# A change to a kernel

A Trainium2 kernel in raw Bass. Each change is traced through the code before it is run; then its result is given, and at the end why.

## The inputs

From the reference program:

~~~python
kernel_name = 'mk_conv_seq_d2_conv_nhwc384_r4_8acd6d'
~~~

The reference program's inputs, by name, type and shape:

~~~text
x: float32 [16, 16, 16, 96]
L0_conv_n1_g: float32 [96]
L0_conv_n1_b: float32 [96]
L0_conv_w_in: float32 [96, 192]
L0_conv_b_in: float32 [192]
L0_conv_k_conv: float32 [3, 3, 1, 192]
L0_conv_on_g: float32 [192]
L0_conv_on_b: float32 [192]
L0_conv_w_out: float32 [192, 96]
L0_conv_b_out: float32 [96]
L0_conv_n2_g: float32 [96]
L0_conv_n2_b: float32 [96]
L0_conv_w1: float32 [96, 384]
L0_conv_b1: float32 [384]
L0_conv_w2: float32 [384, 96]
L0_conv_b2: float32 [96]
L1_conv_norm1_scale: float32 [96]
L1_conv_norm1_bias: float32 [96]
L1_conv_Wu: float32 [96, 96]
L1_conv_bu: float32 [96]
L1_conv_Wg: float32 [96, 96]
L1_conv_bg: float32 [96]
L1_conv_A: float32 [96, 96]
L1_conv_norm2_scale: float32 [96]
L1_conv_norm2_bias: float32 [96]
L1_conv_mlp_w1: float32 [96, 384]
L1_conv_mlp_b1: float32 [384]
L1_conv_mlp_w2: float32 [384, 96]
L1_conv_mlp_b2: float32 [96]
~~~

## The kernel

This version passes the check below. Parts that the changes do not touch are left out, as marked.

~~~python
from contextlib import ExitStack
import concourse.bass as bass
from concourse import mybir
F32 = mybir.dt.float32
F32R = mybir.dt.float32r
ALU = mybir.AluOpType
ACT = mybir.ActivationFunctionType
IMAGES, SIDE, D = 16, 16, 96
INNER, HIDDEN, STEPS = 2 * D, 4 * D, 8
DECAY, GAIN = 0.6, 0.4
P = 128
TOKENS = SIDE * SIDE
TILES = IMAGES // 2
TILE = 2 * TOKENS
CHUNKS = TILE // P
HB = INNER - P
HJ = HIDDEN // P
ROW = SIDE + 2
IMG = (SIDE + 1) * ROW
BANK = 512
AT_A = BANK - IMG
AT_B = ROW + 2
TAPS = [(dy, dx) for dy in (-1, 0, 1) for dx in (-1, 0, 1)]
# ... lines 24 to 26 left out
T_BANK = 0
V_BANK = 6
# ... lines 29 to 31 left out
WO_COPIES = 5
L1_COPIES = 8
L1_HIGH = 4
COLS = (["n1_g", "n1_b", "b_inA", "b_inB"] + [f"kA{t}" for t in range(9)] + [f"kB{t}" for t in range(9)]
        + ["on_gA", "on_gB", "on_bA", "on_bB", "n2_g", "n2_b", "b1_0", "b1_1", "b1_2",
# ... lines 37 to 43 stand in the diff
def peeled(i, k):
    return isinstance(i, int) and i == k
def is_last(t):
    return peeled(t, TILES - 1)
def wait(engine, sem, count):
    if not isinstance(count, int) or count > 0:
        engine.wait_ge(sem, count)
def build(nc, x, cols_d, rows_d, w0_d, w1_d, mix_d, ident_d, out):
    x_d = x.rearrange("(t i p) f -> t p i f", i=2, p=P)
    out_d = out.rearrange("(t i p) f -> t p i f", i=2, p=P)
    with ExitStack() as ctx:
        def sb(name, cols, dt=F32, rows=P):
            return ctx.enter_context(nc.sbuf_tensor(name, [rows, cols], dt))
# ... lines 57 to 60 left out
        bank = {b: ctx.enter_context(nc.psum_tensor(f"bank{b}", [P, 512], F32)) for b in (0, 1, 4, 5)}
        bank[2], bank[3] = pA[:, 0:BANK], pA[:, BANK:2 * BANK]
        bank[6], bank[7] = pM[:, 0:BANK], pM[:, BANK:2 * BANK]
        pB = bank[1]
        cols = sb("cols", len(COLS))
        rows = sb("rows", 3 * D)
        w0 = sb("w0", 1248)
        w1 = sb("w1", 960)
        mix = sb("mix", 2 * TOKENS)
# ... lines 70 to 75 stand in the diff
            ("wi_h", 384), ("w1_h", 384), ("m1_h", 384), ("ug_h", 2 * D)))
        wi_l, w1_l, m1_l, ug_l = (sb(n, c, F32R) for n, c in (
            ("wi_l", 384), ("w1_l", 384), ("m1_l", 384), ("ug_l", 2 * D)))
        woA_f, woB_f = sb("woA_f", D), sb("woB_f", D)
        woA, woBB = sb("woA", D), sb("woBB", 2 * D)
        woB0, woB1 = woBB[:, 0:D], woBB[:, D:2 * D]
        a_half, lhs_ug, lhs_m1 = sb("a_half", D), sb("lhs_ug", D), sb("lhs_m1", D)
        bias = sb("bias", 16)
        brow, brow_p, wo_mean = sb("brow", D), sb("brow_p", D), sb("wo_mean", D)
        B = {n: bias[:, k:k + 1] for k, n in enumerate(
            ["b1_0", "b1_1", "b1_2", "m1_0", "m1_1", "m1_2", "u", "g", "u_neg_half", "g_half"])}
        def col(name, n=P):
            k = COLS.index(name)
            return cols[0:n, k:k + 1]
        x_all = sb("x_all", TILES * CHUNKS * D)
        st1, var1, rs1 = sb("st1", 12), sb("var1", 4), sb("rs1", 4)
# ... lines 92 to 100 left out
        cA = [sb(f"cA{k}", (2 * SIDE + 1) * SIDE) for k in range(2)]
        cB = [sb(f"cB{k}", TOKENS) for k in range(2)]
        local = sb("local", 2 * 2 * INNER)
        mixed = sb("mixed", 2 * 2 * INNER)
        mcA, mcB = sb("mcA", TILE), sb("mcB", TOKENS)
        xb, x2 = sb("xb", CHUNKS * D), sb("x2", CHUNKS * D)
        hid = sb("hid", HJ * TILE)
# ... lines 108 to 111 left out
        hid1 = sb("hid1", HJ * TILE)
        s = {n: sem(n) for n in (
# ... lines 114 to 120 stand in the diff
            "bn2_step", "var2_ready", "ln2_step", "xn2_ready", "x2b_ready", "tr2_done", "x2_split", "x2_lo",
            "hid_psum", "gelu_done", "w2_done", "x3_ready",
# ... lines 123 to 129 left out
        def half(h):
            return slice(h * TOKENS, (h + 1) * TOKENS)
        def rec(k, h):
            return bank[REC_BANK[2 * h + k % 2]][0:D, 0:TOKENS]
        def run(engine, body0, body1, turn, head=lambda i: None):
            for i in range(-2, 3):
                body0(i)
            for i in range(3, TILES - 2):
                body0(i)
            for i in range(TILES - 2, TILES + 1):
# ... lines 140 to 144 left out
            for i in range(3, TILES - 2):
                body1(i)
            for i in range(TILES - 2, TILES + 2):
                body1(i)
        def ln2_bank(t):
            return bank[1 if t >= TILES - 2 else 0]
        def w_out_bank(t):
            return bank[1 if t >= TILES - 1 else 0]
# ... lines 153 to 159 left out
            return v[0:D, :].rearrange("c (i p a) -> c i a p", i=2, a=2)
        def scan_psum():
# ... lines 162 to 167 stand in the diff
            shifted = (p_home(c)[:, atA:atA + (2 * SIDE + 1) * ROW], pB[:, atB:atB + SIDE * ROW])
            return [(acc[c % 2][:, :].rearrange("c (r w) -> c r w", w=SIDE),
                     src.rearrange("c (r w) -> c r w", w=ROW)[:, :, 0:SIDE])
                    for acc, src in zip((cA, cB), shifted)]
        def image(p, at):
            return p[:, at:at + SIDE * ROW].rearrange("c (r w) -> c r w", w=ROW)[:, :, 0:SIDE]
        @block.sync
        def _(sp):
# ... lines 176 to 186 left out
            sp.dma_start(w1[:, :], w1_d).then_inc(s["w1_loaded"], 16)
            for t in range(3, TILES):
                load_x(t)
            for t in range(TILES):
                sp.wait_ge(s["y_ready"], t + 1)
                sp.dma_start(out_d[t], y[:, :].rearrange("p (i f) -> p i f", i=2)).then_inc(s["y_stored"], 16)
            sp.wait_ge(s["y_stored"], 16 * TILES)
        @block.gpsimd
        def _(pool):
            pool.memset(ones[:, :], 1.0).then_inc(s["ones_set"], 1)
# ... lines 197 to 202 left out
            ones_row = ones[D:D + 1, :].unsqueeze(1).broadcast_to([1, CHUNKS, P])
            for k, (row, op) in enumerate(((xh1, ALU.mult), (xl1, ALU.subtract))):
# ... lines 205 to 210 left out
            def inverse_std(rs, var, step):
                pool.tensor_tensor(rs[:, :], var[:, :], power[:, :], ALU.pow).then_inc(step, 1)
            def minus_mean(ng, st, step):
                pool.tensor_tensor(ng[:, :], st[:, 1:12:3], minus[:, :], ALU.mult).then_inc(step, 1)
            def normalize(xn, v, ng, rs, ready):
                for k in range(CHUNKS):
                    pool.tensor_scalar(xn[:, k * D:(k + 1) * D], v[:, k * D:(k + 1) * D], ng[:, k:k + 1],
                                       rs[:, k:k + 1], ALU.add, ALU.mult).then_inc(ready, 1)
            def add_row(res, v, row, ready):
# ... lines 220 to 225 stand in the diff
                for lhs, name in ((lhs_ug, "s3"), (lhs_m1, "s4")):
                    pool.tensor_scalar(lhs[0:D, :], ident[0:D, 0:D], -1.0 / D, col(name, D), ALU.add, ALU.mult)\
                        .then_inc(s["lhs1_ready"], 1)
# ... lines 229 to 232 left out
            def setup_w_out():
                pool.wait_ge(s["wo_copied"], WO_COPIES)
                pool.wait_ge(s["rows_loaded"], 16)
                pool.tensor_tensor(brow[:, :], brow_p[:, :], rows[:, 0:D], ALU.add).then_inc(s["brow_ready"], 1)
                pool.wait_ge(s["onb_ready"], 4)
                for k, (res, v, lo, hi) in enumerate(((woA, woA_f, 0, P), (woB0, woB_f, 0, HB),
                                                      (woB1, woB_f, HB, P))):
                    wait(pool, s["wo_ready"], k)
                    pool.tensor_tensor(res[lo:hi, :], v[lo:hi, :], wo_mean[lo:hi, :], ALU.add)\
                        .then_inc(s["wo_ready"], 1)
                pool.wait_ge(s["wo_ready"], 3)
            def setup2():
                for count, low, v, high in ((3, ug_l, ug_f, ug_h), (4, m1_l, m1_f, m1_h)):
                    pool.wait_ge(s["prep_high"], count)
                    pool.tensor_tensor(low[0:D, :], v[0:D, :], high[0:D, :].bitcast(F32), ALU.subtract)\
# ... lines 248 to 253 stand in the diff
                    split_low(xl1, xc1, xh1).then_inc(s["x1_lo"], 1)
                if tile_known(g):
                    pool.wait_ge(s["x2_split"], 2 * g + 2)
                    wait(pool, s["hid_psum"], 3 * g)
# ... lines 258 to 267 stand in the diff
                    pool.wait_ge(s["varm_ready"], m + 1)
# ... lines 269 to 275 stand in the diff
                    inverse_std(rs2, var2, s["ln2_step"])
                    wait(pool, s["tr2_done"], m)
# ... lines 278 to 280 left out
                if tile_known(c):
                    pool.wait_ge(s["x_loaded"], 16 * c + 16)
                    if peeled(i, 0):
                        setup_w_out()
# ... lines 285 to 287 left out
            def ln3_std(n):
                if tile_known(n):
                    pool.wait_ge(s["var3_ready"], n + 1)
                    wait(pool, s["xn3_ready"], 4 * n)
                    inverse_std(rs3, var3, s["ln3_step"])
# ... lines 293 to 298 left out
            def head(i):
                if i == TILES - 2:
                    ln3_std(0)
                if i == TILES - 1:
                    ln3_std(1)
            def turn():
                body0(TILES + 1)
# ... lines 306 to 308 left out
            def body1(i):
                n, c, m = i + 2, i, i - 1
                if tile_known(m):
                    pool.wait_ge(s["var4_ready"], m + 1)
                    wait(pool, s["xn4_ready"], 4 * m)
                    inverse_std(rs4, var4, s["ln4_step"])
# ... lines 315 to 322 left out
        def _(act):
            act.dma_start(cols[:, :], cols_d).then_inc(s["cols_loaded"], 16)
            act.dma_start(ident[:, :], ident_d).then_inc(s["ident_loaded"], 16)
            act.dma_start(rows[:, :], rows_d.broadcast_to([P, 3 * D])).then_inc(s["rows_loaded"], 16)
            def split_high(xc, xh, src, done):
                act.activation(xc, src, ACT.Copy).then_inc(done, 1)
                act.activation(xh, src, ACT.Copy).then_inc(done, 1)
            def w0s(name, n=P):
                return w0[0:n, W0[name][0]:W0[name][1]]
            def setup_on():
                act.wait_ge(s["cols_loaded"], 16)
                act.wait_ge(s["ones_set"], 1)
                for res, name in ((onbA, "on_bA"), (onbB, "on_bB")):
                    act.activation(res[:, :], ones[:, :], ACT.Copy, scale=col(name)).then_inc(s["onb_ready"], 1)
                act.wait_ge(s["w0_loaded"], 16)
                for res, w, name in ((woA_f, "w_outA", "on_gA"), (woB_f, "w_outB", "on_gB")):
                    act.activation(res[:, :], w0s(w), ACT.Copy, scale=col(name)).then_inc(s["onb_ready"], 1)
            def setup_w1():
                act.wait_ge(s["w0_rest_loaded"], 16)
                act.activation(w1_f[0:D, :], w0s("w1", D), ACT.Copy, scale=col("n2_g", D)).then_inc(s["w1_high"], 1)
                act.wait_ge(s["w1_high"], 1)
# ... lines 344 to 354 stand in the diff
                act.activation(a_half[0:D, :], w1[0:D, W1["A"][0]:W1["A"][1]], ACT.Copy, scale=0.5)\
# ... lines 356 to 370 stand in the diff
                    act.activation(B[name][0:D], B[source][0:D], ACT.Copy, scale=scale)\
                       .then_inc(s["prep_high"], 1)
                act.activation(ug_h[0:D, :], ug_f[0:D, :], ACT.Copy).then_inc(s["prep_high"], 1)
                act.activation(m1_h[0:D, :], m1_f[0:D, :], ACT.Copy).then_inc(s["prep_high"], 1)
            def gelu0(g, banks, parts=range(HJ)):
                if 0 in parts:
                    wait(act, s["w2_done"], g)
                for j in parts:
                    act.wait_ge(s["hid_psum"], 3 * g + j + 1)
                    act.activation(hid[:, j * TILE:(j + 1) * TILE], bank[banks[j]][:, :], ACT.Gelu,
                                   bias=B[f"b1_{j}"]).then_inc(s["gelu_done"], 1)
            def split3(f):
                if tile_known(f):
# ... lines 384 to 386 left out
                    act.activation(xh3[0:D, :], bank[T_BANK][0:D, :], ACT.Copy).then_inc(s["x3_split"], 1)
            def normalize1(n):
                if not tile_known(n):
                    return
                act.wait_ge(s["ln1_step"], n + 1)
                act.wait_ge(s["x_loaded"], 16 * n + 16)
                wait(act, s["trx_done"], n)
                xt = x_tile(n)
                for k in range(CHUNKS):
                    act.activation(xn1[:, k * D:(k + 1) * D], xt[:, k * D:(k + 1) * D], ACT.Copy,
                                   scale=rs1[:, k:k + 1]).then_inc(s["xn1_ready"], 1)
            def first_taps(f, groups=(0, 1)):
                if not tile_known(f):
                    return
# ... lines 401 to 406 stand in the diff
            def body0(i):
                n, f, m, g = i + 2, i + 1, i - 1, i - 2
                if tile_known(m):
                    for k in range(2):
                        if k == 0:
                            act.wait_ge(s["cT_done"], 2 * m + 2)
                            wait(act, s["mix_done"], 2 * m)
                        act.activation(local[:, k * 384:(k + 1) * 384], bank[4 + k][:, 0:384],
# ... lines 415 to 421 stand in the diff
                    if peeled(f, 0):
# ... lines 423 to 428 stand in the diff
                    wait(act, s["hid_psum"], 3 * g)
                    split_high(xc2[0:D, :], xh2[0:D, :], ln2_bank(g)[0:D, :], s["x2_split"])
                if tile_known(m):
                    wait(act, s["mtr_done"], m)
                    wait(act, s["varm_ready"], m)
                    for a in range(2):
# ... lines 435 to 440 stand in the diff
                    act.activation(mcA[:, :], bank[4][:, :], ACT.Copy).then_inc(s["mc_ready"], 1)
                    act.activation(mcB[:, :], bank[5][:, 0:TOKENS], ACT.Copy).then_inc(s["mc_ready"], 1)
# ... lines 443 to 470 stand in the diff
            def evac_gu(c):
                if tile_known(c):
# ... lines 473 to 475 left out
                    act.activation(th[c % 2][0:D, :], bank[g_bank][0:D, :], ACT.Tanh, bias=B["g_half"][0:D],
                                   scale=0.5).then_inc(s["gu_ready"], 1)
                    act.wait_ge(s["gu_psum"], 2 * c + 2)
                    act.activation(nu[c % 2][0:D, :], bank[u_bank][0:D, :], ACT.Identity,
                                   bias=B["u_neg_half"][0:D], scale=-0.5).then_inc(s["gu_ready"], 1)
            def scale_rows(xn, v, rs, ready):
                for k in range(CHUNKS):
                    act.activation(xn[:, k * D:(k + 1) * D], v[:, k * D:(k + 1) * D], ACT.Copy,
                                   scale=rs[:, k:k + 1]).then_inc(ready, 1)
# ... lines 485 to 496 left out
            def turn():
                body0(TILES + 1)
                split3(1)
                gelu0(TILES - 1, M1_BANK)
                act.preload_act_table(ACT.Gelu_apprx_tanh)
            def body1(i):
                f, c, m, g = i + 1, i, i - 1, i - 2
                def gelu(j):
                    if tile_known(g):
# ... lines 506 to 508 left out
                        act.activation(hid1[:, j * TILE:(j + 1) * TILE], bank[M1_BANK[j]][:, :],
                                       ACT.Gelu_apprx_tanh, bias=B[f"m1_{j}"]).then_inc(s["gelu1_done"], 1)
# ... lines 511 to 517 left out
                if tile_known(m):
# ... lines 519 to 521 left out
                    act.activation(xh4[0:D, :], bank[T_BANK][0:D, :], ACT.Copy).then_inc(s["x4_split"], 1)
# ... lines 523 to 525 left out
        def _(dve):
            def pairs(v):
                return [v[:, 2 * a * D:2 * (a + 1) * D].rearrange("p (j c) -> p c j", j=2) for a in range(2)]
            def stats(st, var, sources, width, eps, step, ready, t, between=lambda a: None):
# ... lines 530 to 534 left out
                dve.tensor_scalar(var[:, :], st[:, 2:12:3], 1.0 / width, eps, ALU.mult, ALU.add).then_inc(ready, 1)
            def setup_p():
                for p in (bank[2], bank[3], pB, bank[6], bank[7]):
                    dve.memset(p[:, :], 0.0).then_inc(s["p_zero"], 1)
            def setup_lhs():
                dve.wait_ge(s["cols_loaded"], 16)
                dve.wait_ge(s["ident_loaded"], 16)
                dve.tensor_scalar(lhs_w[0:D, 0:D], ident[0:D, 0:D], -1.0 / D, col("n1_g", D),
                                  ALU.add, ALU.mult).then_inc(s["lhs_ready"], 1)
                dve.tensor_copy(lhs_w[0:D, D:D + 1], col("n1_b", D)).then_inc(s["lhs_ready"], 1)
                dve.wait_ge(s["pads_zero"], 2)
                dve.tensor_copy(lhs_bA[:, D:D + 1], col("b_inA")).then_inc(s["lhs_ready"], 1)
                dve.tensor_copy(lhs_bB[:, D:D + 1], col("b_inB")).then_inc(s["lhs_ready"], 1)
            def setup_w_in():
                dve.wait_ge(s["lhs_psum"], 1)
                dve.tensor_copy(wi_h[0:D + 1, :], bank[5][0:D + 1, 0:384]).then_inc(s["wi_ready"], 1)
                dve.wait_ge(s["wi_ready"], 1)
                dve.tensor_tensor(wi_l[0:D + 1, :], bank[5][0:D + 1, 0:384],
                                  wi_h[0:D + 1, :].bitcast(F32), ALU.subtract).then_inc(s["wi_ready"], 1)
                dve.wait_ge(s["x1_split"], 2)
# ... lines 555 to 576 left out
            def head(i):
                if i == TILES - 2:
                    ln3_stats(0)
                if i == TILES - 1:
                    ln3_stats(1)
            def body0(i):
                n, c, m, e = i + 2, i, i - 1, i - 3
                def tap(k, groups=(0, 1)):
# ... lines 585 to 595 stand in the diff
                    setup_p()
                if peeled(i, -1):
                    setup_lhs()
                    setup_w_in()
                def ln1_stats(between=lambda grp: None):
                    dve.wait_ge(s["x_loaded"], 16 * n + 16)
                    wait(dve, s["ln1_step"], n)
                    stats(st1, var1, pairs(x_tile(n)), D, EPS0, s["bn1_step"], s["var1_ready"], n, between)
                if tile_known(n) and not peeled(i, 0):
                    ln1_stats(lambda grp: tap(1, [grp]))
# ... lines 606 to 611 left out
                if peeled(i, TILES):
# ... lines 613 to 617 left out
                def mixed_stats(a):
                    if tile_known(m):
# ... lines 620 to 622 left out
                        dve.bn_stats(stm[:, 6 * a:6 * a + 6],
                                     mixed[:, a * 2 * INNER:(a + 1) * 2 * INNER].rearrange("p (j c) -> p c j", j=2))\
# ... lines 625 to 629 left out
                if tile_known(m):
                    dve.wait_ge(s["bnm_step"], 2 * m + 2)
                    dve.tensor_scalar(varm[:, :], stm[:, 2:12:3], 1.0 / INNER, EPS0, ALU.mult, ALU.add)\
# ... lines 633 to 635 left out
                if peeled(i, TILES):
                    first_h(0)
                if tile_known(m):
# ... lines 639 to 643 left out
                    for k in range(CHUNKS):
                        at = 2 * (k % 2) + k // 2
                        dve.scalar_tensor_tensor(out=x2[:, k * D:(k + 1) * D], in0=w_out_bank(m)[:, k * D:(k + 1) * D],
                                                 scalar=rsm[:, at:at + 1], in1=xb[:, k * D:(k + 1) * D],
                                                 op0=ALU.mult, op1=ALU.add).then_inc(s["x2_ready"], 1)
# ... lines 649 to 651 left out
            def step(c, k, halves=(0, 1)):
                if tile_known(c):
                    if k in (0, 2) and 0 in halves:
                        wait(dve, s["hs_step"], 2 * c - 1 + k // 2)
                    for h in halves:
                        dve.wait_ge(s["step_done"], HALF_STEPS * c + 2 * k + h + 1)
                        dve.scalar_tensor_tensor(out=moved(c, k + 1)[0:D, half(h)], in0=th[c % 2][0:D, half(h)],
                                                 scalar=1.0, in1=step_bank(k, h), op0=ALU.add, op1=ALU.mult)\
                           .then_inc(s["q_ready"], 1)
            def first_h(c):
                dve.wait_ge(s["gu_ready"], 2 * c + 2)
                wait(dve, s["h8_ready"], 2 * (c - 1))
                dve.scalar_tensor_tensor(out=hs[c % 2][0:D, :], in0=th[c % 2][0:D, :], scalar=-1.0,
                                         in1=nu[c % 2][0:D, :], op0=ALU.add, op1=ALU.mult).then_inc(s["q_ready"], 1)
# ... lines 666 to 672 left out
            def turn():
# ... lines 674 to 682 left out
                residual3(TILES - 1, bank[T_BANK])
# ... lines 684 to 719 left out
        def _(pe):
            def wc0(name, lo=0, hi=None, n=P):
                a, b = W0[name]
                return w0[0:n, a + lo:b if hi is None else a + hi]
            def wc1(name, lo=0, hi=None, n=P):
                a, b = W1[name]
                return w1[0:n, a + lo:b if hi is None else a + hi]
            def setup_w_in():
                pe.wait_ge(s["w_in_loaded"], 16)
                pe.wait_ge(s["lhs_ready"], 4)
                pe.matmul(bank[5][0:D + 1, 0:384], lhs_w[0:D, :], wc0("w_in", n=D), start=True, stop=True)
                pe.matmul(bank[5][0:D + 1, 0:P], lhs_bA[:, :], ident[:, :], start=False, stop=True,
                          skip_group_check=True)
                pe.matmul(bank[5][0:D + 1, P:P + HB], lhs_bB[0:HB, :], ident[0:HB, 0:HB], start=False, stop=True,
                          skip_group_check=True)
                pe.matmul(bank[5][0:D + 1, 3 * P - HB:3 * P], lhs_bB[0:HB, :], ident[0:HB, 0:HB], start=False,
                          stop=True, skip_group_check=True).then_inc(s["lhs_psum"], 1)
            def keep_warm(count):
                pe.wait_ge(s["ones_set"], 1)
                moving = ones[:, :].unsqueeze(1).broadcast_to([P, 2, P])
# ... lines 740 to 771 stand in the diff
                    if by_chunk is not None:
                        pe.wait_ge(by_chunk, k + 1)
                    last = pe.transpose(dst[0:D, k * P:(k + 1) * P], src[:, k * D:(k + 1) * D], ident[:, :])
                last.then_inc(done, 1)
            def three_passes(dst, wh, wl, xh, xl, first=True, last=True):
                pe.matmul(dst, wh, xh, start=first, stop=False)
                pe.matmul(dst, wh, xl, start=False, stop=False)
                return pe.matmul(dst, wl, xh, start=False, stop=last)
# ... lines 780 to 787 left out
            def mlp2(e, j, psum):
                pe.wait_ge(s["gelu_done"], 3 * e + max(j + 1, 2))
                for k in range(CHUNKS):
                    last = pe.matmul(psum[:, k * D:(k + 1) * D],
                                     hid[:, j * TILE + k * P:j * TILE + (k + 1) * P],
                                     wc0("w2", j * D, (j + 1) * D), start=(j == 0 and k == 0),
                                     stop=(j == HJ - 1), skip_group_check=True)
                if j == HJ - 1:
                    last.then_inc(s["w2_done"], 1)
            def ln3_transposes(f):
                pe.wait_ge(s["xn3_ready"], 4 * f + 4)
                if peeled(f, 0):
                    pe.wait_ge(s["x2_ready"], 4 * (TILES - 1))
                elif peeled(f, 1):
# ... lines 802 to 805 left out
            def gu(f, k):
                if k == 0:
                    pe.wait_ge(s["x3_lo"], f + 1)
# ... lines 809 to 815 stand in the diff
            def ln2_transposes(g):
                pe.wait_ge(s["xn2_ready"], 4 * g + 4)
                pe.wait_ge(s["x2_ready"], 4 * g + 4)
# ... lines 819 to 825 stand in the diff
                    if peeled(c, 0) and k == 0:
                        pe.wait_ge(s["mc_ready"], 2 * TILES)
# ... lines 828 to 833 left out
            def w_in_wait(f, n):
                if n == 0:
                    pe.wait_ge(s["x1_split"], 2 * f + 2)
                    if f == 0:
                        pe.wait_ge(s["wi_ready"], 2)
                        pe.wait_ge(s["x_rows_set"], 2)
                        pe.wait_ge(s["p_zero"], P_BANKS)
# ... lines 841 to 850 stand in the diff
                        last = pe.matmul(image(p_home(f), AT_A + im * IMG), w[0:D + 1, 0:P],
                                         x_[0:D + 1, im * TOKENS:(im + 1) * TOKENS],
# ... lines 853 to 859 stand in the diff
                                         x_[0:D + 1, im * TOKENS:(im + 1) * TOKENS],
                                         start=im == 0 and n == 0, stop=im == 1 and n == 2)
                last.then_inc(s["p_psum"], 1)
            def body0(i):
# ... lines 864 to 900 stand in the diff
                if peeled(i, TILES):
                    ln3_transposes(0)
                if tile_known(g):
                    ln2_transposes(g)
                if tile_known(m):
# ... lines 906 to 908 left out
                    for a in range(2):
                        for k in range(2):
                            last = pe.matmul(bank[4 + a][:, 0:384],
# ... lines 912 to 923 stand in the diff
                    for im in range(2):
                        for a in range(2):
                            src = mixed[:, a * 384 + 2 * P * im:a * 384 + 2 * P * im + P]
                            k = 2 * im + a
                            pe.transpose(bank[4][:, k * P:(k + 1) * P], src, ident[:, :])
                    for a in range(2):
                        last = pe.transpose(bank[5][:, a * P:(a + 1) * P], mixed[:, a * 384 + P:a * 384 + 2 * P],
                                            ident[:, :])
                    last.then_inc(s["mtr_done"], 1)
                if peeled(i, TILES):
                    gu(0, 0)
# ... lines 935 to 945 stand in the diff
                                  start=(k == 0), stop=False, skip_group_check=True)
                    pe.wait_ge(s["mc_ready"], 2 * m + 2)
                    for a in range(2):
                        pair = w_out_bank(m)[:, 0:384].rearrange("p (i a c) -> p a i c", i=2, a=2)[:, a]
                        last = pe.matmul(pair, mcB[:, a * P:(a + 1) * P], woBB[:, :], start=False, stop=True,
                                         skip_group_check=True)
                    last.then_inc(s["wout_done"], 1)
                if mlp1_now:
                    pe.wait_ge(s["gelu_done"], 3 * g + 1)
# ... lines 955 to 963 stand in the diff
                rec_step(0, 0)
                mlp2(last - 1, 0, bank[7])
                rec_step(0, 1)
                mlp2(last - 1, 1, bank[7])
                rec_step(0, 2)
                mlp2(last - 1, 2, bank[7])
                ln2_transposes(last)
# ... lines 971 to 973 left out
                mlp1(last, 0, bank[M1_BANK[0]])
                pe.wait_ge(s["x3_ready"], last)
                mlp1(last, 1, bank[M1_BANK[1]])
                rec_step(0, 5)
                mlp1(last, 2, bank[M1_BANK[2]])
                pe.wait_ge(s["x3_lo"], 2)
                mlp2(last, 0, bank[T_BANK])
                rec_step(0, 6)
                mlp2(last, 1, bank[T_BANK])
                mlp2(last, 2, bank[T_BANK])
# ... lines 984 to 991 left out
            def body1(i):
                f, c, m, g = i + 1, i, i - 1, i - 2
                def m1(j):
                    if tile_known(g):
# ... lines 996 to 998 left out
                        elif tile_known(c):
# ... lines 1000 to 1003 left out
                def m2(j):
                    if tile_known(g):
                        pe.wait_ge(s["gelu1_done"], 3 * g + j + 1)
                        for k in range(CHUNKS):
                            last = pe.matmul(bank[V_BANK][:, k * D:(k + 1) * D],
                                             hid1[:, j * TILE + k * P:j * TILE + (k + 1) * P],
                                             wc1("m2", j * D, (j + 1) * D), start=(j == 0 and k == 0),
                                             stop=(j == HJ - 1), skip_group_check=True)
                        if j == HJ - 1:
                            last.then_inc(s["m2_done"], 1)
                m1(0)
                if tile_known(m):
                    if peeled(m, 0):
                        pe.wait_ge(s["x3_ready"], TILES)
                    else:
                        pe.wait_ge(s["x4_lo"], m)
                    for k in range(CHUNKS):
                        if k % 2 == 0:
                            pe.wait_ge(s["h8_ready"], 2 * m + 1 + k // 2)
                        last = pe.transpose(bank[T_BANK][:, k * D:(k + 1) * D], h8[0:D, k * P:(k + 1) * P],
                                            ident[0:D, 0:D])
                    last.then_inc(s["trh_done"], 1)
                m1(1)
# ... lines 1027 to 1052 left out
def kernel(**inputs):
# ... lines 1054 to 1068 left out
    taps = a["L0_conv_k_conv"].reshape(9, INNER)
# ... lines 1070 to 1083 left out
    w1 = np.zeros((P, 960), np.float32)
# ... lines 1085 to 1089 left out
    at = np.arange(SIDE)
# ... lines 1091 to 1102 left out
~~~

## The check

Each version is built for the chip and then run in the instruction-level simulator with its race detector on. The run must end, and the outputs must be finite and agree with the reference within bounds. A version can fail by a data race, a semaphore race, a deadlock, NaN or inf, wrong values, a read of memory that it has not written, or a refusal by the build. The simulator fills memory that was never written with NaN and refuses most reads of bytes that still belong to an earlier tile.

## Change 1, to the kernel above

~~~diff
--- before.py
+++ after.py
@@ -37,7 +37,7 @@
            "s3", "c3", "bu", "bg", "s4", "c4", "m1_0", "m1_1", "m1_2"])
 W0 = {"w_in": (0, 384), "w_outA": (384, 480), "w_outB": (480, 576), "w1": (576, 960), "w2": (960, 1248)}
 W0_EARLY = 576
-WARM_UP, WARM_BETWEEN = 5, 4
+WARM_UP, TAPS_AHEAD = 5, 5
 W1 = {"Wu": (0, 96), "Wg": (96, 192), "A": (192, 288), "m1": (288, 672), "m2": (672, 960)}
 def tile_known(t):
     return not isinstance(t, int) or 0 <= t < TILES
@@ -70,6 +70,7 @@
         ident = sb("ident", P)
         ones = sb("ones", P)
         onbA, onbB = sb("onbA", P), sb("onbB", P)
+        p_first, diag = sb("p_first", AT_B + IMG + ROW + 2), sb("diag", 9 * P)
         w1_f, m1_f, ug_f = sb("w1_f", 384), sb("m1_f", 384), sb("ug_f", 2 * D)
         lhs_w, lhs_bA, lhs_bB = sb("lhs_w", D + 1), sb("lhs_bA", D + 1), sb("lhs_bB", D + 1)
         wi_h, w1_h, m1_h, ug_h = (sb(n, c, F32R) for n, c in (
@@ -114,7 +115,7 @@
             "cols_loaded", "ident_loaded", "w_in_loaded", "rows_loaded", "w0_loaded", "w0_rest_loaded", "mix_loaded",
             "w1_loaded", "ones_set", "pads_zero", "x_rows_set", "p_zero", "lhs_ready", "lhs_psum", "wi_ready",
             "onb_ready", "wo_psum", "wo_copied", "wo_ready", "brow_ready", "w1_high", "w1_low",
-            "lhs1_ready", "l1_psum", "l1_copied", "prep_high", "prep_low",
+            "lhs1_ready", "diag_ready", "l1_psum", "l1_copied", "prep_high", "prep_low",
             "x_loaded", "bn1_step", "var1_ready", "ln1_step", "xn1_ready", "trx_done", "x1_split", "x1_lo",
             "p_psum", "tap0_done", "conv_step", "cT_done", "local_ready", "mix_done", "mixed_ready",
             "bnm_step", "varm_ready", "lnm_step", "mtr_done", "mc_ready", "wout_done", "xb_ready", "x2_ready",
@@ -162,6 +163,8 @@
             return bank[0][0:D, :].rearrange("c (i a p) -> c i a p", i=2, a=2)
         def p_home(c):
             return pM if c == 1 else pA
+        def conv_count(c, k, grp):
+            return k if c == 0 else 16 * c - 8 + 2 * k - 1 + grp
         def tap_views(c, k):
             dy, dx = TAPS[k]
             atA, atB = AT_A + dy * ROW + dx, AT_B + dy * ROW + dx
@@ -220,6 +223,12 @@
                 pool.tensor_tensor(res.rearrange("p (k c) -> p k c", c=D),
                                    v.rearrange("p (k c) -> p k c", c=D),
                                    row.unsqueeze(1).broadcast_to([P, CHUNKS, D]), ALU.add).then_inc(ready, 1)
+            def setup_diag():
+                pool.wait_ge(s["cols_loaded"], 16)
+                pool.wait_ge(s["ident_loaded"], 16)
+                for k in range(9):
+                    pool.tensor_scalar(diag[:, k * P:(k + 1) * P], ident[:, :], col(f"kB{k}"), None, ALU.mult)\
+                        .then_inc(s["diag_ready"], 1)
             def setup_lhs1():
                 pool.wait_ge(s["cols_loaded"], 16)
                 pool.wait_ge(s["ident_loaded"], 16)
@@ -248,6 +257,14 @@
                         .then_inc(s["prep_low"], 1)
             def body0(i):
                 n, f, c, m, g = i + 2, i + 1, i, i - 1, i - 2
+                def ln1_std():
+                    pool.wait_ge(s["var1_ready"], n + 1)
+                    wait(pool, s["xn1_ready"], 4 * n)
+                    inverse_std(rs1, var1, s["ln1_step"])
+                if peeled(i, -1):
+                    setup_diag()
+                if peeled(i, 1):
+                    ln1_std()
                 if tile_known(f) and not peeled(f, 0):
                     pool.wait_ge(s["x1_split"], 2 * f + 2)
                     wait(pool, s["p_psum"], 2 * f)
@@ -258,10 +275,8 @@
                     split_low(xl2, xc2, xh2).then_inc(s["x2_lo"], 1)
                 if tile_known(g):
                     add_row(x_tile(g), x2[:, :], rows[:, D:2 * D], s["x2b_ready"])
-                if tile_known(n):
-                    pool.wait_ge(s["var1_ready"], n + 1)
-                    wait(pool, s["xn1_ready"], 4 * n)
-                    inverse_std(rs1, var1, s["ln1_step"])
+                if tile_known(n) and not peeled(i, 1):
+                    ln1_std()
                 if peeled(i, -1):
                     setup_lhs1()
                 if tile_known(m):
@@ -269,7 +284,7 @@
                     inverse_std(rsm, varm, s["lnm_step"])
                     if peeled(i, 1):
                         setup_w1_low()
-                    if peeled(i, 2):
+                    if peeled(i, 3):
                         setup2()
                     pool.wait_ge(s["var2_ready"], m + 1)
                     minus_mean(ng2, st2, s["ln2_step"])
@@ -344,11 +359,11 @@
                 act.activation(w1_h[0:D, :], w1_f[0:D, :], ACT.Copy).then_inc(s["w1_high"], 1)
             def setup_w_out():
                 act.wait_ge(s["wo_psum"], 1)
-                act.activation(brow_p[:, :], bank[4][:, P:P + D], ACT.Copy).then_inc(s["wo_copied"], 1)
-                act.activation(wo_mean[:, :], bank[4][:, 2 * P:2 * P + D], ACT.Copy, scale=-1.0 / INNER)\
+                act.activation(brow_p[:, :], bank[0][:, P:P + D], ACT.Copy).then_inc(s["wo_copied"], 1)
+                act.activation(wo_mean[:, :], bank[0][:, P + D:P + 2 * D], ACT.Copy, scale=-1.0 / INNER)\
                    .then_inc(s["wo_copied"], 1)
                 for j in range(HJ):
-                    act.activation(B[f"b1_{j}"], bank[4][:, j:j + 1], ACT.Identity, bias=col(f"b1_{j}"))\
+                    act.activation(B[f"b1_{j}"], bank[0][:, j:j + 1], ACT.Identity, bias=col(f"b1_{j}"))\
                        .then_inc(s["wo_copied"], 1)
             def setup1():
                 act.wait_ge(s["w1_loaded"], 16)
@@ -356,15 +371,15 @@
                    .then_inc(s["l1_copied"], 1)
                 act.wait_ge(s["l1_psum"], 1)
                 for k, name in enumerate(("u", "g")):
-                    act.activation(B[name][0:D], bank[5][0:D, 2 * D + k:2 * D + k + 1], ACT.Identity,
+                    act.activation(B[name][0:D], bank[0][0:D, HJ + k:HJ + k + 1], ACT.Identity,
                                    bias=col(f"b{name}", D)).then_inc(s["l1_copied"], 1)
                 for j in range(HJ):
-                    act.activation(B[f"m1_{j}"], bank[5][:, 2 * D + 2 + j:2 * D + 3 + j], ACT.Identity,
+                    act.activation(B[f"m1_{j}"], bank[0][:, HJ + 2 + j:HJ + 3 + j], ACT.Identity,
                                    bias=col(f"m1_{j}")).then_inc(s["l1_copied"], 1)
-                act.activation(ug_f[0:D, :], bank[5][0:D, 0:2 * D], ACT.Copy).then_inc(s["l1_copied"], 1)
+                act.activation(ug_f[0:D, :], bank[0][0:D, P + 2 * D:P + 4 * D], ACT.Copy).then_inc(s["l1_copied"], 1)
             def setup_m1():
                 act.wait_ge(s["l1_psum"], 2)
-                act.activation(m1_f[0:D, :], bank[4][0:D, 0:384], ACT.Copy).then_inc(s["l1_copied"], 1)
+                act.activation(m1_f[0:D, :], bank[7][0:D, 0:384], ACT.Copy).then_inc(s["l1_copied"], 1)
             def setup2():
                 act.wait_ge(s["l1_copied"], L1_COPIES)
                 for name, source, scale in (("u_neg_half", "u", -0.5), ("g_half", "g", 0.5)):
@@ -401,6 +416,10 @@
                 for grp in groups:
                     acc, src = tap_views(f, 0)[grp]
                     act.wait_ge(s["p_psum"], 2 * f + 1 + grp)
+                    if peeled(f, 0) and grp == 1:
+                        act.activation(p_first[:, :], pB[:, 0:p_first.shape[1]], ACT.Copy)\
+                           .then_inc(s["tap0_done"], 1)
+                        continue
                     wait(act, s["cT_done"], 2 * (f - 2) + 1 + grp)
                     act.activation(acc, src, ACT.Copy, scale=col(("kA0", "kB0")[grp]))\
                        .then_inc(s["tap0_done"], 1)
@@ -415,7 +434,7 @@
                                        ACT.Copy).then_inc(s["local_ready"], 1)
                 if peeled(i, TILES):
                     split3(0)
-                if tile_known(f):
+                def split1():
                     act.wait_ge(s["trx_done"], f + 1)
                     wait(act, s["x1_lo"], f)
                     wait(act, s["p_psum"], 2 * f)
@@ -423,6 +442,12 @@
                         act.activation(scan_order(xh1), scan_psum(), ACT.Copy).then_inc(s["x1_split"], 2)
                     else:
                         split_high(scan_order(xc1), scan_order(xh1), scan_psum(), s["x1_split"])
+                if peeled(i, 1):
+                    setup_w_out()
+                    normalize1(2)
+                    setup1()
+                elif tile_known(f):
+                    split1()
                 if tile_known(g):
                     act.wait_ge(s["tr2_done"], g + 1)
                     wait(act, s["x2_lo"], g)
@@ -435,6 +460,8 @@
                         act.wait_ge(s["mix_done"], 2 * m + a + 1)
                         act.activation(mixed[:, a * 384:(a + 1) * 384], bank[4 + a][:, 0:384],
                                        ACT.Copy).then_inc(s["mixed_ready"], 1)
+                if peeled(i, 1):
+                    split1()
                 if tile_known(m):
                     act.wait_ge(s["mtr_done"], m + 1)
                     wait(act, s["wout_done"], m)
@@ -443,28 +470,24 @@
                 first_w_in = peeled(i, -1)
                 if first_w_in:
                     first_taps(f)
-                if peeled(i, 0):
-                    setup_w_out()
-                    first_taps(f, [0])
                 if peeled(i, 1):
                     setup_w1()
                 if peeled(i, 2):
+                    setup_m1()
+                if peeled(i, 3):
                     setup2()
                 if peeled(i, TILES):
                     evac_gu(0)
                     normalize3(1)
                 if tile_known(g) and not is_last(g):
                     gelu0(g, (6, 7, 6), (0, 1))
-                normalize1(n)
+                if not peeled(i, 0):
+                    normalize1(n)
                 if tile_known(g) and not is_last(g):
                     gelu0(g, (6, 7, 6), (2,))
                 if first_w_in:
                     setup_on()
-                if peeled(i, 0):
-                    setup1()
-                    setup_m1()
-                    first_taps(f, [1])
-                elif not first_w_in:
+                else:
                     first_taps(f)
                 if peeled(i, TILES - 1):
                     normalize3(0)
@@ -585,11 +608,13 @@
                     if not tile_known(c):
                         return
                     for grp in groups:
+                        if peeled(c, 0) and grp == 1:
+                            continue
                         acc, src = tap_views(c, k)[grp]
                         if k == 1:
                             dve.wait_ge(s["tap0_done"], 2 * c + 1 + grp)
                         else:
-                            dve.wait_ge(s["conv_step"], 16 * c + 2 * k - 3 + grp)
+                            dve.wait_ge(s["conv_step"], conv_count(c, k - 1, grp))
                         dve.scalar_tensor_tensor(out=acc, in0=src, scalar=col(f"k{'AB'[grp]}{k}"), in1=acc,
                                                  op0=ALU.mult, op1=ALU.add).then_inc(s["conv_step"], 1)
                 if peeled(i, -2):
@@ -740,32 +765,42 @@
                 for _ in range(count):
                     pe.matmul(bank[4][:, 0:2 * P].rearrange("p (k c) -> p k c", c=P), ones[:, :], moving,
                               start=True, stop=True)
+            def first_conv_b(half_, taps):
+                pe.wait_ge(s["tap0_done"], 2)
+                for k in taps:
+                    pe.wait_ge(s["diag_ready"], k + 1)
+                    dy, dx = TAPS[k]
+                    at = AT_B + (half_ * SIDE // 2 + dy) * ROW + dx
+                    shifted = p_first[:, at:at + SIDE // 2 * ROW].rearrange("c (r w) -> c r w", w=ROW)[:, :, 0:SIDE]
+                    pe.matmul(bank[4 + half_][:, P:2 * P], shifted, diag[:, k * P:(k + 1) * P],
+                              start=k == 0, stop=k == 8)
             def setup_w_out():
+                pe.wait_ge(s["x1_split"], 4)
                 pe.wait_ge(s["w0_loaded"], 16)
                 pe.wait_ge(s["w0_rest_loaded"], 16)
                 pe.wait_ge(s["onb_ready"], 4)
                 for j in range(HJ):
-                    pe.matmul(bank[4][:, j:j + 1], wc0("w1", j * P, (j + 1) * P, D), col("n2_b", D),
+                    pe.matmul(bank[0][:, j:j + 1], wc0("w1", j * P, (j + 1) * P, D), col("n2_b", D),
                               start=True, stop=True)
-                pe.matmul(bank[4][:, P:P + D], onbA[:, :], wc0("w_outA"), start=True, stop=False)
-                pe.matmul(bank[4][:, P:P + D], onbB[0:HB, :], wc0("w_outB", n=HB), start=False, stop=True)
-                pe.matmul(bank[4][:, 2 * P:2 * P + D], ones[:, :], woA_f[:, :], start=True, stop=False)
-                pe.matmul(bank[4][:, 2 * P:2 * P + D], ones[0:HB, :], woB_f[0:HB, :], start=False, stop=True)\
+                pe.matmul(bank[0][:, P:P + D], onbA[:, :], wc0("w_outA"), start=True, stop=False)
+                pe.matmul(bank[0][:, P:P + D], onbB[0:HB, :], wc0("w_outB", n=HB), start=False, stop=True)
+                pe.matmul(bank[0][:, P + D:P + 2 * D], ones[:, :], woA_f[:, :], start=True, stop=False)
+                pe.matmul(bank[0][:, P + D:P + 2 * D], ones[0:HB, :], woB_f[0:HB, :], start=False, stop=True)\
                   .then_inc(s["wo_psum"], 1)
             def setup1():
                 pe.wait_ge(s["w1_loaded"], 16)
                 pe.wait_ge(s["wi_ready"], 2)
                 pe.wait_ge(s["lhs1_ready"], 2)
-                pe.matmul(bank[5][0:D, 2 * D:2 * D + 1], wc1("Wu", n=D), col("c3", D), start=True, stop=True)
-                pe.matmul(bank[5][0:D, 2 * D + 1:2 * D + 2], wc1("Wg", n=D), col("c3", D), start=True, stop=True)
+                pe.matmul(bank[0][0:D, HJ:HJ + 1], wc1("Wu", n=D), col("c3", D), start=True, stop=True)
+                pe.matmul(bank[0][0:D, HJ + 1:HJ + 2], wc1("Wg", n=D), col("c3", D), start=True, stop=True)
                 for j in range(HJ):
-                    pe.matmul(bank[5][:, 2 * D + 2 + j:2 * D + 3 + j], wc1("m1", j * P, (j + 1) * P, D),
+                    pe.matmul(bank[0][:, HJ + 2 + j:HJ + 3 + j], wc1("m1", j * P, (j + 1) * P, D),
                               col("c4", D), start=True, stop=True)
-                pe.matmul(bank[5][0:D, 0:2 * D], lhs_ug[0:D, :], w1[0:D, 0:2 * D], start=True, stop=True)\
+                pe.matmul(bank[0][0:D, P + 2 * D:P + 4 * D], lhs_ug[0:D, :], w1[0:D, 0:2 * D], start=True, stop=True)\
                   .then_inc(s["l1_psum"], 1)
             def setup2():
-                pe.wait_ge(s["wo_copied"], WO_COPIES)
-                pe.matmul(bank[4][0:D, 0:384], lhs_m1[0:D, :], wc1("m1", n=D), start=True, stop=True)\
+                pe.wait_ge(s["conv_step"], conv_count(1, 8, 0))
+                pe.matmul(bank[7][0:D, 0:384], lhs_m1[0:D, :], wc1("m1", n=D), start=True, stop=True)\
                   .then_inc(s["l1_psum"], 1)
             def transposes(dst, src, done, by_chunk=None):
                 for k in range(CHUNKS):
@@ -809,7 +844,7 @@
                     if peeled(f, 0):
                         pe.wait_ge(s["prep_high"], L1_HIGH)
                         pe.wait_ge(s["prep_low"], 2)
-                        pe.wait_ge(s["conv_step"], 16 * TILES)
+                        pe.wait_ge(s["conv_step"], conv_count(TILES - 1, 8, 1))
                 w = slice((1, 0)[k] * D, ((1, 0)[k] + 1) * D)
                 three_passes(bank[gu_bank(f)[k]][0:D, :], ug_h[0:D, w], ug_l[0:D, w],
                              xh3[0:D, :], xl3[0:D, :]).then_inc(s["gu_psum"], 1)
@@ -819,7 +854,7 @@
                 if g < TILES - 2:
                     pe.wait_ge(s["x1_split"], 2 * min(g + 3, TILES - 1) + 2)
                 elif g == TILES - 2:
-                    pe.wait_ge(s["conv_step"], 16 * TILES)
+                    pe.wait_ge(s["conv_step"], conv_count(TILES - 1, 8, 1))
                 transposes(ln2_bank(g), xn2, s["tr2_done"])
             def rec_step(c, k):
                 if tile_known(c):
@@ -841,10 +876,8 @@
                 if n == 2:
                     pe.wait_ge(s["x1_lo"], f + 1)
             def w_in_a(f):
-                if f == 2:
-                    pe.wait_ge(s["conv_step"], 15)
-                elif f > 2:
-                    pe.wait_ge(s["conv_step"], 16 * f - 1)
+                if f >= 2:
+                    pe.wait_ge(s["conv_step"], conv_count(0 if f == 2 else f - 1, 8, 0))
                 for n, (w, x_) in enumerate(passes):
                     w_in_wait(f, n)
                     for im in range(2):
@@ -853,7 +886,10 @@
                                          start=n == 0, stop=n == 2)
                 last.then_inc(s["p_psum"], 1)
             def w_in_b(f):
-                wait(pe, s["conv_step"], 16 * f)
+                if f == 1:
+                    pe.wait_ge(s["tap0_done"], 2)
+                elif f > 1:
+                    pe.wait_ge(s["conv_step"], conv_count(f - 1, 8, 1))
                 for im in range(2):
                     for n, (w, x_) in enumerate(passes):
                         last = pe.matmul(image(pB, AT_B), w[0:D + 1, P * (im + 1):P * (im + 2)],
@@ -864,37 +900,47 @@
                 f, m, g, e = i + 1, i - 1, i - 2, i - 3
                 if peeled(i, -2):
                     keep_warm(WARM_UP)
-                if peeled(i, 1):
-                    pe.wait_ge(s["wo_copied"], WO_COPIES)
-                    pe.wait_ge(s["l1_copied"], L1_COPIES)
                 if tile_known(e):
                     mlp2(e, 0, bank[7])
                 if tile_known(m):
                     wait(pe, s["mc_ready"], 2 * m)
                     for grp, parts in enumerate((((0, cA[m % 2], 0), (2, cA[m % 2], 2 * P + SIDE)),
                                                  ((1, cB[m % 2], 0),))):
-                        pe.wait_ge(s["conv_step"], 16 * m + 15 + grp)
+                        if peeled(m, 0) and grp == 1:
+                            continue
+                        pe.wait_ge(s["conv_step"], conv_count(m, 8, grp))
                         for k in range(2):
                             for part, acc, at in parts:
                                 last = pe.transpose(bank[4 + k][:, part * P:(part + 1) * P],
                                                     acc[:, at + k * P:at + (k + 1) * P], ident[:, :])
-                        last.then_inc(s["cT_done"], 1)
+                        last.then_inc(s["cT_done"], 2 if peeled(m, 0) else 1)
                 if peeled(i, -1):
                     setup_w_in()
-                if peeled(i, 0):
-                    keep_warm(WARM_BETWEEN)
-                if tile_known(f):
+                def ln1_transposes():
                     if not peeled(f, 0):
                         pe.wait_ge(s["xn1_ready"], 4 * f + 4)
                     if peeled(f, 1):
                         pe.wait_ge(s["x1_lo"], 1)
+                    if peeled(f, 2):
+                        pe.wait_ge(s["wo_copied"], WO_COPIES)
+                        pe.wait_ge(s["l1_copied"], L1_COPIES - 1)
                     wait(pe, s["x1_split"], 2 * f)
                     wait(pe, s["x2_ready"], 4 * m)
                     if peeled(i, -1):
                         pe.wait_ge(s["ident_loaded"], 16)
                     transposes(bank[0], xn1, s["trx_done"], s["xn1_ready"] if peeled(f, 0) else None)
                 if peeled(i, 0):
+                    first_conv_b(0, range(TAPS_AHEAD))
+                if peeled(i, 1):
                     setup_w_out()
+                    setup1()
+                elif tile_known(f):
+                    ln1_transposes()
+                if peeled(i, 0):
+                    first_conv_b(0, range(TAPS_AHEAD, 9))
+                    first_conv_b(1, range(9))
+                if peeled(i, 2):
+                    setup2()
                 if tile_known(e):
                     mlp2(e, 1, bank[7])
                     mlp2(e, 2, bank[7])
@@ -912,12 +958,14 @@
                                              mix[:, k * TOKENS + a * P:k * TOKENS + (a + 1) * P],
                                              local[:, k * 384:(k + 1) * 384], start=(k == 0), stop=(k == 1))
                         last.then_inc(s["mix_done"], 1)
+                if peeled(i, 1):
+                    ln1_transposes()
                 mlp1_now = tile_known(g) and not is_last(g)
                 if mlp1_now:
                     if peeled(g, 0):
                         pe.wait_ge(s["w1_high"], 2)
                         pe.wait_ge(s["w1_low"], 1)
-                        pe.wait_ge(s["conv_step"], 31)
+                        pe.wait_ge(s["conv_step"], conv_count(1, 8, 0))
                     mlp1(g, 0, bank[6])
                 if tile_known(m):
                     pe.wait_ge(s["mixed_ready"], 2 * m + 2)
@@ -935,11 +983,14 @@
                     gu(0, 1)
                 if mlp1_now:
                     wait(pe, s["x3_ready"], g)
+                    if peeled(g, 0):
+                        pe.wait_ge(s["l1_copied"], L1_COPIES)
                     mlp1(g, 1, bank[7])
                 if tile_known(m):
                     pe.wait_ge(s["mc_ready"], 2 * m + 1)
                     if peeled(m, 0):
                         pe.wait_ge(s["wo_ready"], 3)
+                        pe.wait_ge(s["x1_split"], 6)
                     wait(pe, s["x2_split"], 2 * m)
                     for k in range(CHUNKS):
                         pe.matmul(w_out_bank(m)[:, k * D:(k + 1) * D], mcA[:, k * P:(k + 1) * P], woA[:, :],
@@ -955,9 +1006,6 @@
                     mlp1(g, 2, bank[6])
                 if tile_known(f):
                     w_in_a(f)
-                    if peeled(i, 0):
-                        setup1()
-                        setup2()
                     w_in_b(f)
             def turn():
                 last = TILES - 1
~~~

### Trace

1. Hunks in order.
- Constants: WARM_BETWEEN goes, TAPS_AHEAD=5 comes.
- Buffers and semaphore: `p_first` (20+306+18+2 = 346 columns), `diag` (9*128) and `diag_ready`.
- `conv_count` replaces the `16*c` arithmetic on `conv_step`.
- Pool: `setup_diag` at i=-1, `ln1_std` first at i=1, `setup2` at i=3.
- ACT: `setup_w_out` and `setup1` read bank 0, `setup_m1` reads bank 7. `first_taps(0)` group 1 copies pB to `p_first`. The i=1 order becomes setup_w_out, normalize1(2), setup1, mixed, split1.
- DVE: tile 0 skips group 1.
- PE: `first_conv_b` writes banks 4 and 5, the setups move to bank 0 at i=1, setup2 moves to bank 7 at i=2, `cT_done` rises by 2 for tile 0, and several waits are new.

2. `conv_count`. Does it match the increments? Tile 0 does taps 1..8 on group 0 only, giving counts 1..8, and `return k` agrees. Tile 1: tap 1 gives 16-8+2-1 = 9 and 10, tap 8 gives 23 and 24. Tile 2: tap 8 gives 39 and 40. Tile 7 ends at 112-8+15+1 = 120 = 8+7*16. Tap k waits for `conv_count(c, k - 1, grp)`: tile 0 tap 2 waits for 1, tile 1 tap 2 group 1 waits for 10. The counts agree.

3. `tap0_done` and `p_first`. For f=0 ACT raises it to 1 (cA[0]) and 2 (`p_first`, after `p_psum` >= 2). DVE tap 1 of tile 0 needs 1. PE `w_in_b(1)` waits for 2 before it overwrites pB, and the copy posts the 2. ACT is a strict FIFO and all increments come from it, so the 2 cannot be an f=1 tap.

4. `first_conv_b` bounds and values. The lowest start is 20-18-1 = 1. The highest is 20+(8+1)*18+1 = 183, plus 144 = 327, inside 346. Output is positions by channels in columns P:2P, which is part 1 of the removed cB transposes. The diagonal carries kB per (image, channel) partition, as `scalar=col("kB..")` did. The stationary operand is a two-level free pattern of 8 by 16 = 128 columns. The Trainium skill states no bar on that, so some doubt stays about a builder shape check. Gap columns come from the zeroed pB, covered by `p_zero`.

5. Banks 4 and 5 for it. Was bank 5 still being read by DVE for `wi_l`? `w_in_wait(0, 0)` holds PE for `wi_ready` >= 2 earlier in its queue. Bank 4 was only touched by keep_warm. At i=1 the transposes write parts 0 and 2. As the Trainium skill's PSUM page has it, a first_mm clears bits and not data, so part 1 survives after its finished group. ACT then waits for `cT_done` >= 2, posted by the last transpose. PE matmuls complete in order, so both conv groups are in.

6. `cT_done` count. Tile 0 gives 2 at once, tile 1 gives 3 and 4. ACT `first_taps(2)` wants 1 and 2, and f=3 wants 3 and 4. All fit.

7. Progress at i=0 and 1. Pool at i=0 reaches setup_w_out and waits for `wo_copied` 5, now produced by ACT at i=1. What must Pool have posted before? `x1_lo` 2 and `ln1_step` 3 both come earlier in its i=0 body. PE at i=1 needs `conv_step` 8 (DVE tile 0), then `x1_split` 4, `onb_ready` 4 and `lhs1_ready` 2 (Pool i=-1). ACT needs `cT_done` 2, `wo_psum`, `ln1_step` 3, `trx_done` 2 and `l1_psum` 1. PE then needs `xn1_ready` 12, `wo_copied` 5 and `l1_copied` 7. ACT `setup1` gives 1+2+3+1 = 7. ACT mixed copies precede `split1`, and PE's mix matmuls precede the f=2 transposes. No cycle.

8. Bank 7. PE `setup2` at i=2 waits for `conv_step` 23, the end of tile 1's pM reads. `mlp1(0, 1, bank[7])` waits for `l1_copied` 8, the copy by `setup_m1`. Pool and ACT `setup2` both sit at i=3. ACT's depends only on `l1_copied` 8 and its own earlier work, so Pool's wait for `prep_high` resolves.

9. Bank 0 at i=1. Old contents: ACT's split of f=1, guarded by `pe.wait_ge(s["x1_split"], 4)`. PE `setup_w_out` then writes columns 0:3 and 128:320, and its last matmul does `.then_inc(s["wo_psum"], 1)`. ACT `setup_w_out` waits `act.wait_ge(s["wo_psum"], 1)` and reads `bank[0][:, P:P + D]`, `bank[0][:, P + D:P + 2 * D]` and `bank[0][:, j:j + 1]`: five reads over all four quadrants.

10. What does PE do meanwhile? Directly after comes `setup1`, with waits `w1_loaded` 16, `wi_ready` 2, `lhs1_ready` 2. None is posted by ACT after those reads. It writes `bank[0][0:D, HJ:HJ + 1]`, `bank[0][:, HJ + 2 + j:...]` and `bank[0][0:D, P + 2 * D:P + 4 * D]`. Bytes are disjoint (3:8, 320:512), but bank and quadrants are the same. The wait for `wo_copied` stands only in `ln1_transposes` under `peeled(f, 2)`, later in the queue.

11. Could something else order the two? In the earlier version wo used bank 4 and l1 used bank 5, with bank 4's reuse behind `wo_copied`. In the new one nothing separates them: ACT starts on `wo_psum`, and PE goes on without a wait for ACT. The Trainium skill's PSUM page says that a TensorE write and a ScalarE read in one bank and quadrant at once raise PSUM_COLLISION even at disjoint columns, and gives the rule to guard by bank. In time they are close: ACT has two 384-column local copies to do after `cT_done`, while PE does seven small fp32 matmuls and then setup1's six. An overlap is plausible, and no order prevents it.

12. Remaining places on bank 0. ACT `setup1` reads after `l1_psum`, and PE's next bank 0 write waits for `l1_copied` 7, which closes that pair. The w_out matmuls wait for `x1_split` 6, behind split1's reads. The next bank 0 user, the f=3 transposes, waits for `x2_ready` 4. `diag` is written once and read behind `diag_ready` k+1.

13. Weighing. Counts, values and progress hold. The stationary pattern of step 4 is a small doubt. The one unguarded pair is PE `setup1` writing bank 0 against ACT `setup_w_out` reading bank 0, present on every schedule as a missing order. The forecast is a PSUM bank conflict reported as a data race. The remaining chance is that the detector passes over disjoint bytes or that the timing keeps them apart.

Verdict before the run: it fails with a data race (chance of passing: 27 in 100).

### Result

The version was refused by the build.

~~~text
AssertionError: matmul: the stationary operand (lhsT) lowers to [[346, 128], [18, 8], [1, 16]], which must be a [K, M] pattern with exactly one free dimension (got 3 dims including the partition dim); slice or rearrange lhsT so its free dims merge (the compiler back end: "RHS AP can only have one free dimension")
  line 1096, in _: run(pe, body0, body1, turn)
  line 137, in run: body0(i)
  line 933, in body0: first_conv_b(0, range(TAPS_AHEAD))
  line 775, in first_conv_b: pe.matmul(bank[4 + half_][:, P:2 * P], shifted, diag[:, k * P:(k + 1) * P],
~~~

## Trying a fix

The message says that the stationary operand lowers to [[346, 128], [18, 8], [1, 16]], though a stationary operand takes one free dimension. 346 is the row of `p_first`; 18 and 8 are `ROW` and half of `SIDE`; 16 is `SIDE`. The change's `shifted` view drops two gap columns per row, so its eight rows cannot merge, for any tap. Step 4 only suspected this. A repair has to supply 128 adjacent positions per tap. Swapping operands would give channels by positions, so instead ACT compacts pB once per dx into 18 rows of 16; dy and the half then only move the start by whole rows. Also mended is the bank 0 overlap of steps 10 and 11: PE `setup1` must wait for `wo_copied`.

~~~diff
--- before.py
+++ after.py
@@ -71,5 +71,6 @@
         ones = sb("ones", P)
         onbA, onbB = sb("onbA", P), sb("onbB", P)
-        p_first, diag = sb("p_first", AT_B + IMG + ROW + 2), sb("diag", 9 * P)
+        p_first = [sb(f"p_first{k}", (SIDE + 2) * SIDE) for k in range(3)]
+        diag = sb("diag", 9 * P)
         w1_f, m1_f, ug_f = sb("w1_f", 384), sb("m1_f", 384), sb("ug_f", 2 * D)
         lhs_w, lhs_bA, lhs_bB = sb("lhs_w", D + 1), sb("lhs_bA", D + 1), sb("lhs_bB", D + 1)
@@ -116,5 +117,5 @@
             "w1_loaded", "ones_set", "pads_zero", "x_rows_set", "p_zero", "lhs_ready", "lhs_psum", "wi_ready",
             "onb_ready", "wo_psum", "wo_copied", "wo_ready", "brow_ready", "w1_high", "w1_low",
-            "lhs1_ready", "diag_ready", "l1_psum", "l1_copied", "prep_high", "prep_low",
+            "lhs1_ready", "diag_ready", "p_copied", "l1_psum", "l1_copied", "prep_high", "prep_low",
             "x_loaded", "bn1_step", "var1_ready", "ln1_step", "xn1_ready", "trx_done", "x1_split", "x1_lo",
             "p_psum", "tap0_done", "conv_step", "cT_done", "local_ready", "mix_done", "mixed_ready",
@@ -418,6 +419,9 @@
                     act.wait_ge(s["p_psum"], 2 * f + 1 + grp)
                     if peeled(f, 0) and grp == 1:
-                        act.activation(p_first[:, :], pB[:, 0:p_first.shape[1]], ACT.Copy)\
-                           .then_inc(s["tap0_done"], 1)
+                        for k in range(3):
+                            at = AT_B - ROW + k - 1
+                            src = pB[:, at:at + (SIDE + 2) * ROW].rearrange("c (r w) -> c r w", w=ROW)[:, :, 0:SIDE]
+                            act.activation(p_first[k][:, :].rearrange("c (r w) -> c r w", w=SIDE), src, ACT.Copy)\
+                               .then_inc(s["tap0_done" if k == 2 else "p_copied"], 1)
                         continue
                     wait(act, s["cT_done"], 2 * (f - 2) + 1 + grp)
@@ -767,10 +771,11 @@
                               start=True, stop=True)
             def first_conv_b(half_, taps):
+                pe.wait_ge(s["p_copied"], 2)
                 pe.wait_ge(s["tap0_done"], 2)
                 for k in taps:
                     pe.wait_ge(s["diag_ready"], k + 1)
                     dy, dx = TAPS[k]
-                    at = AT_B + (half_ * SIDE // 2 + dy) * ROW + dx
-                    shifted = p_first[:, at:at + SIDE // 2 * ROW].rearrange("c (r w) -> c r w", w=ROW)[:, :, 0:SIDE]
+                    at = (half_ * SIDE // 2 + dy + 1) * SIDE
+                    shifted = p_first[dx + 1][:, at:at + P]
                     pe.matmul(bank[4 + half_][:, P:2 * P], shifted, diag[:, k * P:(k + 1) * P],
                               start=k == 0, stop=k == 8)
@@ -792,4 +797,5 @@
                 pe.wait_ge(s["wi_ready"], 2)
                 pe.wait_ge(s["lhs1_ready"], 2)
+                pe.wait_ge(s["wo_copied"], WO_COPIES)
                 pe.matmul(bank[0][0:D, HJ:HJ + 1], wc1("Wu", n=D), col("c3", D), start=True, stop=True)
                 pe.matmul(bank[0][0:D, HJ + 1:HJ + 2], wc1("Wg", n=D), col("c3", D), start=True, stop=True)
~~~

Each stationary operand is now 128 contiguous columns; the last tap of half 1 ends at 160 + 128 = 288, the buffer's width. The pB reads span columns 1 to 326. `tap0_done` still reaches 2, and `p_copied` orders the other two copies. ACT needs only `wo_psum` before posting `wo_copied`, so the new wait closes no cycle. Risks are 518 more columns of SBUF and later faults hidden by the build error, such as a left-out wait on `conv_step`; both look moderate. Chance of passing: 77 in 100.

The patched version passed the check.

The pass confirms that contiguous 128-column stationary operands build and give values within bounds; the patched version was not run on a chip. The patch cures the refusal, at the cost of three pB copies in place of one. No run tested the `wo_copied` wait alone; it orders `setup1`'s writes to bank 0 after ACT's reads by `setup_w_out`. "ACT needs only `wo_psum`" is false: `act.wait_ge(s["cT_done"], 2 * m + 2)` stands earlier in its queue, already served by PE. The pB reads end at column 3 + 17 * 18 + 15 = 324, not 326, which is only the last column of the slice before the gap columns are dropped. "A repair has to supply 128 adjacent positions" is stricter than the message, which asks for one free dimension.

## Why change 1 failed

The deciding rule comes from the build's own assertion, which quotes the compiler back end: a stationary operand has one free dimension. Before the change, the padded rows met PE only as matmul outputs. The shifted windows of `tap_views` were inputs of ACT and DVE, and PE transposed `cB` in contiguous slices of 128 columns, so the rule was kept.

On a chip. The build refuses this version, so no program exists and nothing reaches a chip.

The trace in hindsight. Step 4 found the pattern, "a two-level free pattern of 8 by 16 = 128 columns", and left it as "some doubt". The other printed stationary operands were not compared. `lhs_w[0:D, :]`, `ones[:, :]`, `onbA[:, :]`, `lhs_bA[:, :]`, `mcA[:, k * P:(k + 1) * P]`, `hid[...]` and the `mix` slices each have one free run. Multi-level patterns such as `image(...)` and `moving` stand only as output or moving operand. That contrast, with `ROW` 18 against `SIDE` 16, pointed at the operand. Step 13 then ranked a possible bank conflict above a refusal that would come before any run.

Steps 9 to 11 read the order correctly: nothing in the failing version holds PE `setup1` off bank 0 while ACT reads after `wo_psum`. Whether the checker would report it was not run, since the refusal came first and the patched version already holds the `wo_copied` wait.

To carry over. When a change makes a windowed view of a padded image a matmul's stationary operand, work out its steps and counts: in a window of several rows and columns, a row step that differs from the window width leaves two free dims, which this builder refuses for lhsT.
